# A change to a kernel

A Trainium2 kernel in raw Bass. Each change is traced through the code before it is run; then its result is given, and at the end why.

## The kernel

This version passes the check below. Parts that the changes do not touch are left out, as marked.

~~~python
import numpy as np
import concourse.bass as bass
from concourse import mybir
from concourse.alu_op_type import AluOpType as ALU
ACT = mybir.ActivationFunctionType
F32 = mybir.dt.float32
U32 = mybir.dt.uint32
I32 = mybir.dt.int32
F32R = mybir.dt.float32r
AX = mybir.AxisListType
P = 128
LN_EPS = 1e-5
MASKED = -3.0e38
class SbufMap:
    def __init__(self, nc):
        self.nc = nc
        self.at = -(-nc.sbuf_base // 32) * 32
    def region(self, nbytes):
        start, self.at = self.at, self.at + -(-nbytes // 32) * 32
        assert self.at <= self.nc.sbuf_usable_end, self.at
        return start
    def tensor(self, name, shape, dtype=F32):
        return self.inside([self.region(4 * int(np.prod(shape[1:]))), None], name, shape, dtype)
    def inside(self, cursor, name, shape, dtype=F32):
        nbytes = -(-4 * int(np.prod(shape[1:])) // 32) * 32
        t = self.nc.alloc_sbuf_tensor_at(name, shape, dtype, offset=cursor[0])
        cursor[0] += nbytes
        assert cursor[1] is None or cursor[0] <= cursor[1], name
        return t
def build(nc, x, ctxT, wqT, wkvT, woT, gateT, guT, dnT, sguT, sdnT, out):
    NB, SQ, H = x.shape
    L = ctxT.shape[0]
    C = H // P
    HD = 32
    NH = H // HD
    R = P // HD
    E = guT.shape[0]
    F = dnT.shape[1]
    FS = sdnT.shape[0]
    T = NB * SQ
    TOPK = 2
# ... lines 42 to 110 stand in the diff
    rowsum = sb("rowsum", [SQ, R, C])
    rrow = sb("rrow", [SQ, R, C])
    bn1, mv1, var1, rstd1 = (sb(n, [SQ, NB, k]) for n, k in (("bn1", 6), ("mv1", 2), ("var1", 1), ("rstd1", 1)))
    bn2, mv2, var2, rstd2 = (sb(n, [SQ, NB, k]) for n, k in (("bn2", 6), ("mv2", 2), ("var2", 1), ("rstd2", 1)))
    minus_half = sb("minus_half", [SQ, 1])
    sb = lambda name, shape, dtype=F32: m.inside(keep, name, shape, dtype)
    tri = sb("tri", [SQ, SQ])
    ones = sb("ones", [SQ, P])
# ... lines 119 to 122 left out
    rt = lambda name: sb(name, [SQ, NB, E])
# ... lines 124 to 127 left out
    picked = sb("picked", [SQ, NB + 1, E])
    before = sb("before", [SQ, NB + 1, E])
    count = sb("count", [P, E])
# ... lines 131 to 139 left out
    eid_f = sb("eid_f", [1, NT])
    eid = m.inside(small, "eid", [1, NT], I32)
    bank = [nc.alloc_psum_tensor(f"bank{i}", [P, 512], F32) for i in range(8)]
    S = bank[0:4]
    A, B, CC, D = bank[4:8]
# ... lines 145 to 158 stand in the diff
    def chunked(b, n=H):
        return b[0:SQ, 0:n]
    def wait_alone(eng, sem, value):
        eng.wait_ge(sem, value)
        eng.nop(nofuse=True)
    with nc.Block() as block:
        @block.sync
        def _(sp):
            sp.dma_start(ctx[:, :, :], ctxT[:, :, 0:SQ]).then_inc(s["ctx"], 16)
            sp.dma_start(xres[:, 0, :], x[0]).then_inc(s["x0"], 16)
            sp.dma_start(w_kv[:, :], wkvT).then_inc(s["wkv"], 16)
            sp.dma_start(xres[:, 1:NB, :], x[1:NB].rearrange("b q d -> q b d")).then_inc(s["xrest"], 16)
# ... lines 171 to 180 stand in the diff
                k2 = F // P * P
                at = w_dn[:, e * DN:(e + 1) * DN].rearrange("p (k d) -> p k d", d=H)
# ... lines 183 to 202 stand in the diff
                sp.dma_start(ys_dram[bass.ds(i * P, P), :], y_sb[:, :]).then_inc(s["yst"], 16)
            load_x(0)
            for i in (1, 2):
                sp.wait_ge(s["Tx"], i)
                load_x(i)
            with sp.Fori(3, NT) as i:
                sp.wait_ge(s["Tx"], i)
                load_x(i)
                sp.wait_ge(s["ey"], i - 2)
                store_y(i - 3)
            for i in range(NT - 3, NT):
                sp.wait_ge(s["ey"], i + 1)
                store_y(i)
            for b in range(NB):
                sp.wait_ge(s["fin"], b + 1)
                sp.dma_start(out[b], xres[:, b, :]).then_inc(s["out"], 16)
            sp.wait_ge(s["out"], 16 * NB)
        @block.gpsimd
        def _(pool):
# ... lines 222 to 235 left out
            def rstd(n, stats, var, rs, mv, own_sem, done):
# ... lines 237 to 239 left out
                pool.tensor_tensor(rs[:, n, :], var[:, n, :], minus_half[:, :], ALU.pow).then_inc(s[done], 1)
            for n in range(NB):
                rstd(n, "st1", var1, rstd1, mv1, "rs1a", "rs1b")
            pool.wait_ge(s["wo"], 16)
            pool.tensor_copy(w_o2[0][:, :, :], w_o[:, :, :]).then_inc(s["wo_hi"], 1)
            pool.wait_ge(s["wo_hi"], 1)
            pool.tensor_tensor(w_o2[1][:, :, :], w_o[:, :, :], w_o2[0][:, :, :].bitcast(F32), ALU.subtract)\
                .then_inc(s["wo_lo"], 1)
# ... lines 248 to 256 left out
            own(pool.iota(thresh[:, :, :], [[0, E], [P, T // P]], base=0, channel_multiplier=0,
                          allow_small_or_imprecise_dtypes=True))
            own(pool.iota(tile_no[:, :, :], [[1, NT], [0, E]], base=0, channel_multiplier=0,
                          allow_small_or_imprecise_dtypes=True))
# ... lines 261 to 276 stand in the diff
                last = w_dn[0:w, bass.ds(e * DN + 2 * H, H)]
                if not first:
                    pool.wait_ge(s["edn"], len(FK) * i)
# ... lines 280 to 282 left out
                    .then_inc(s["dn_lo2"], 1)
                wait_alone(pool, s["dn_hi"], 2 * (i + 1))
                pool.tensor_tensor(dn2[1][:, 1, :], w_dn[:, bass.ds(e * DN + H, H)], dn2[0][:, 1, :].bitcast(F32),
# ... lines 286 to 293 stand in the diff
            pool.wait_ge(s["pad"], 2)
            dn_parts(0, first=True)
            with pool.Fori(1, NT) as i:
                dn_parts(i)
            pool.wait_ge(s["yst"], 16 * NT)
            for b in range(NB):
                for k in range(TOPK):
                    pool.indirect_dma_start(
                        out=y_tok[:, b, k, :], out_offset=None, in_=ys_dram[:, :],
                        in_offset=bass.IndirectOffsetOnAxis(ap=slot_i[:, k, b:b + 1], axis=0)).then_inc(s_gat[b], 16)
        @block.tensor
        def _(pe):
            def transposes(dst, src):
                for c in range(C):
                    ins = pe.transpose(dst[:, c * SQ:(c + 1) * SQ], src[:, c * P:(c + 1) * P], ident[0:SQ, 0:SQ])
                return ins
            def product(dst, terms, start=True, stop=True):
                passes = [(a[i], b[j]) for a, b in terms for i, j in ((1, 0), (0, 1), (0, 0))]
                for n, (a, b) in enumerate(passes):
                    ins = pe.matmul(dst, a, b, start=start and n == 0, stop=stop and n == len(passes) - 1)
                return ins
            def both(pair, *at):
                return tuple(t[at] for t in pair)
            every = slice(None)
            def t1(n, bank_):
                pe.wait_ge(s["xn"], n + 1)
                transposes(bank_, xn[n % 2]).then_inc(s["T1"], 1)
# ... lines 321 to 323 left out
            def k_proj(k, j, bank_):
                product(bank_[:, 0:W], [(both(w_kv2, every, slice(j * P, (j + 1) * P)),
                                         both(ctx2, every, slice(k * BLK, (k + 1) * BLK), every))]).then_inc(s["K"], 1)
# ... lines 327 to 329 left out
            def out_proj(n, first, last):
                pe.wait_ge(s["oT_hi"], n + 1)
                pe.wait_ge(s["oT_lo"], n + 1)
                ins = product(D[0:SQ, :], [(both(oT, every, c, every), both(w_o2, every, c, every))
                                           for c in range(first, last)], first == 0, last == C)
                if last == C:
# ... lines 336 to 342 stand in the diff
                pe.wait_ge(s["KT"], C * (k + 1))
                for c in range(C):
                    for r in range(R):
                        rows = slice(HD * r, HD * (r + 1))
                        ins = pe.matmul(S[r][0:SQ, c * SQ:(c + 1) * SQ], qT[k][rows, c, cols], kT[k][rows, c, cols],
                                        start=True, stop=True)
                        if c == C - 1:
                            ins.then_inc(s["S"], 1)
# ... lines 351 to 363 left out
            for n in range(BLK, NB):
                pe.wait_ge(s["QT"], n - BLK + 1)
                t1(n, bank[n])
            pe.wait_ge(s["xnT_hi"], BLK + 1)
            pe.wait_ge(s["xnT_lo"], BLK + 1)
# ... lines 369 to 371 left out
            def fill(j):
                q_proj(1, j, D)
                k_proj(1, j, CC)
            fill(0)
            for b in range(NB):
# ... lines 377 to 384 stand in the diff
                        pe.wait_ge(s["x1"], b - 1)
                    pe.wait_ge(s["KT"], C + b + 1)
                    if b >= 1:
# ... lines 388 to 399 stand in the diff
                        ins = pe.transpose((A, B)[r % 2][0:SQ, c * SQ:(c + 1) * SQ], prob[r][:, c, :],
                                           ident[0:SQ, 0:SQ])
                    ins.then_inc(s["PT"], 1)
                    if b >= 1 and r == 1:
                        pe.wait_ge(s["QT"], C * NBLK if b >= C - 1 else C + b + 2)
                        if b >= 2:
                            pe.wait_ge(s["x1"], b - 1)
                        if b == 1:
                            pe.wait_ge(s["wo_hi"], 1)
                            pe.wait_ge(s["wo_lo"], 1)
# ... lines 410 to 412 left out
                pe.wait_ge(s["KT"], C * NBLK if b >= C - 1 else C + b + 2)
                for h in range(NH):
                    r, c = h % R, h // R
                    if c == 0:
                        pe.wait_ge(s["probT"], R * b + r + 1)
                    ins = pe.matmul(CC[HD * r:HD * (r + 1), c * SQ:(c + 1) * SQ], v_sb[:, h * HD:(h + 1) * HD],
                                    probT[r][:, c, :], start=True, stop=True)
                ins.then_inc(s["O"], 1)
                if b + 1 < NB:
                    v_proj(b + 1)
# ... lines 423 to 470 stand in the diff
                for c in range(C):
                    pe.wait_ge(s["gu_hi"], C * i + c + 1)
                    pe.wait_ge(s["gu_lo"], C * i + c + 1)
                    for n, (x_, w_) in enumerate(((0, 1), (0, 0), (1, 0))):
                        for dst, f0 in ((S[0], 0), (S[1], F)):
                            ins = pe.matmul(dst[:, 0:F], xsT[x_][:, c, :], gu2[w_][:, c, f0:f0 + F],
                                            start=c == 0 and n == 0, stop=c == C - 1 and n == 2)
                    ins.then_inc(s["eg"], 1)
            def t_x(i):
                pe.wait_ge(s["xin"], 16 * i + 16)
                for c in range(C):
                    ins = pe.transpose(S[2][:, c * P:(c + 1) * P], xs_in[:, c * P:(c + 1) * P], ident[:, :])
                ins.then_inc(s["Tx"], 1)
            def down(i):
                pe.wait_ge(s["aT_hi"], i + 1)
                pe.wait_ge(s["aT_lo"], i + 1)
                for j in range(len(FK)):
# ... lines 488 to 492 left out
                    product(A[:, :], [(both(actT_e, every, j, every), both(dn2, every, j, every))],
                            j == 0, j == len(FK) - 1).then_inc(s["edn"], 1)
            def t_act(i):
                pe.wait_ge(s["eact"], i + 1)
# ... lines 497 to 506 stand in the diff
            gate_up(1)
            t_x(2)
            down(0)
            t_act(1)
            with pe.Fori(2, NT - 1) as i:
# ... lines 512 to 517 left out
            pe.wait_ge(s["ey"], NT - 2)
            down(NT - 2)
            t_act(NT - 1)
            pe.wait_ge(s["ey"], NT - 1)
            down(NT - 1)
        @block.scalar
        def _(act):
            def copy_out(dst, src, sem):
                act.activation(dst, src, ACT.Copy).then_inc(s[sem], 1)
            def as_chunks(b, w=SQ, p=P):
                return b[0:p, 0:C * w].rearrange("p (c q) -> p c q", c=C)
            def hi(dst, src, sem):
                copy_out(dst, src, sem)
            def put_xnT(n, bank_):
                act.wait_ge(s["T1"], n + 1)
                at = n % BLK * SQ
# ... lines 534 to 537 left out
            def put_kT(k, j, bank_):
                act.wait_ge(s["K"], C * k + j + 1)
                copy_out(kT[k][:, j, :], bank_[:, 0:W], "KT")
            def put_v(n):
                act.wait_ge(s["V"], n + 1)
# ... lines 543 to 549 stand in the diff
                    act.wait_ge(s["PT"], R * (b - 1) + r + 1)
                for c in range(C):
                    ins = act.activation(prob[r][:, c, :], score[r][:, c, :], ACT.Exp, bias=negmax[:, r, c:c + 1],
                                         accum_out=rowsum[:, r, c:c + 1])
                ins.then_inc(s["exp"], 1)
            def put_pT(b, r):
                act.wait_ge(s["PT"], R * b + r + 1)
                copy_out(probT[r][:, :, :], as_chunks((A, B)[r % 2], p=SQ), "probT")
            act.wait_ge(s["ctx"], 16)
            hi(ctx2[0][:, :, :], ctx[:, :, :], "ctx_hi")
            act.wait_ge(s["wkv"], 16)
# ... lines 561 to 563 left out
            act.wait_ge(s["wq"], 16)
# ... lines 565 to 574 left out
            put_kT(1, 0, CC)
            for b in range(NB):
                if 1 <= b + 1 < C:
                    put_qT(1, b + 1, D)
# ... lines 579 to 584 stand in the diff
                    if b + 1 < NB:
                        exps(b + 1, r // 2)
                act.wait_ge(s["O"], b + 1)
                hi(oT[0][:, :, :], as_chunks(CC), "oT_hi")
                if b + 1 < NB:
# ... lines 590 to 607 stand in the diff
            def expert(i):
                return act.value_load(eid[0:1, bass.ds(i, 1)], min_val=0, max_val=E - 1)
            def gu_hi(e, i, c, first=False):
# ... lines 611 to 613 left out
            def dn_hi(e, i, first=False):
                for j in range(2):
                    if not first:
                        act.wait_ge(s["edn"], len(FK) * (i - 1) + j + 1)
                    hi(dn2[0][:, j, :], w_dn[:, bass.ds(e * DN + j * H, H)], "dn_hi")
            def silu(i):
                act.wait_ge(s["eg"], C * (i + 1))
                act.activation(silu_e[:, :], S[0][:, 0:F], ACT.Silu).then_inc(s["esil"], 1)
            def put_y(i, wait=True):
                act.wait_ge(s["edn"], len(FK) * (i + 1))
# ... lines 624 to 629 left out
            def step(i, first=False, second=False):
# ... lines 631 to 635 left out
                gu_hi(e_next, i + 1, C - 1)
                dn_hi(e, i, first=first)
# ... lines 638 to 649 stand in the diff
                step(i)
            silu(NT - 1)
            dn_hi(expert(NT - 1), NT - 1)
            put_y(NT - 2)
# ... lines 654 to 656 left out
        def _(dve):
            def stats(n, bn, mv, own_sem, done):
                dve.bn_stats(bn[:, n, :], xres[:, n, :]).then_inc(s[own_sem], 1)
                dve.wait_ge(s[own_sem], n + 1)
# ... lines 661 to 667 stand in the diff
                hi_, lo_ = (t[at] for t in parts)
                dve.tensor_tensor(lo_, src, hi_.bitcast(F32), ALU.subtract).then_inc(s[sem], 1)
            def as_chunks(b, w=SQ):
                return b[:, 0:C * w].rearrange("p (c q) -> p c q", c=C)
            def stats1(n):
                stats(n, bn1, mv1, "bs1", "st1")
# ... lines 674 to 680 stand in the diff
            def add_attention(n):
                dve.wait_ge(s["op"], n + 1)
                dve.tensor_tensor(xres[:, n, :], xres[:, n, :], D[0:SQ, :], ALU.add).then_inc(s["x1"], 1)
# ... lines 684 to 693 stand in the diff
                                         in0=S[r][0:SQ, 0:C * SQ], scalar=SCALE,
                                         in1=mask[:, :, :].rearrange("p c k -> p (c k)"),
                                         op0=ALU.mult, op1=ALU.add).then_inc(s["ms"], 1)
                dve.wait_ge(s["ms"], R * b + r + 1)
                dve.tensor_reduce(negmax[:, r, :], score[r][:, :, :], AX.X, ALU.max, negate=True)\
                   .then_inc(s["mask"], 1)
            def normalised(b, r):
                dve.wait_ge(s["exp"], R * b + r + 1)
                dve.reciprocal(rrow[:, r, :], rowsum[:, r, :]).then_inc(s["rr"], 1)
                dve.wait_ge(s["rr"], R * b + r + 1)
# ... lines 704 to 706 left out
            whole = slice(None)
            dve.wait_ge(s["x0"], 16)
            stats1(0)
            dve.wait_ge(s["ctx"], 16)
            lo(ctx2, ctx[:, :, :], "ctx_hi", 1, "ctx_lo", (whole, whole, whole))
            apply1(0)
            dve.wait_ge(s["wkv"], 16)
# ... lines 714 to 742 left out
            for r in range(R):
                normalised(0, r)
            for b in range(NB):
# ... lines 746 to 751 stand in the diff
                    normalised(b + 1, 0)
                    normalised(b + 1, 1)
                if b >= 1:
                    apply2(b - 1)
                lo(oT, as_chunks(CC), "oT_hi", b + 1, "oT_lo", (whole, whole, whole))
                if b + 1 < NB:
# ... lines 758 to 773 stand in the diff
                ins.then_inc(s["rtc"], 1)
                dve.wait_ge(s["rtc"], cnt[0])
            def over_e(v):
                return v.unsqueeze(2).to_broadcast([SQ, NB, E])
            def pick(p, top, first, oh):
                link(dve.tensor_reduce(top, p[:, :, :], AX.X, ALU.max))
                link(dve.tensor_tensor(eq[:, :, :], p[:, :, :], over_e(top), ALU.is_equal))
# ... lines 781 to 790 stand in the diff
            link(dve.tensor_reduce(lsum[:, :], pexp[:, :, :], AX.X, ALU.add))
            link(dve.reciprocal(lrec[:, :], lsum[:, :]))
            link(dve.tensor_tensor(prb[:, :, :], pexp[:, :, :], over_e(lrec[:, :]), ALU.mult))
# ... lines 794 to 797 left out
            link(dve.tensor_tensor(picked[:, 0:NB, :], oh1[:, :, :], oh2[:, :, :], ALU.add))
            for b in range(NB):
                last = dve.tensor_tensor(before[:, b + 1, :], before[:, b, :], picked[:, b, :], ALU.add)
# ... lines 801 to 809 stand in the diff
            link(dve.tensor_tensor(tilesb[:, :, :], tiles[:, :].unsqueeze(1).to_broadcast([P, E, E]),
# ... lines 811 to 817 stand in the diff
            with nc.allow_low_precision(reason="slots are whole numbers under 2^24, exact in both types"):
                dve.tensor_reduce(slot_i[:, 0, :], slot1[:, :, :], AX.X, ALU.add).then_inc(s["pos"], 1)
                dve.tensor_reduce(slot_i[:, 1, :], slot2[:, :, :], AX.X, ALU.add).then_inc(s["pos"], 1)
            link(dve.tensor_tensor(started[:, :, :], tile_no[:, :, :], base[0:1, :].unsqueeze(1).to_broadcast([1, NT, E]),
# ... lines 822 to 829 stand in the diff
                return dve.value_load(eid[0:1, bass.ds(i, 1)], min_val=0, max_val=E - 1)
            def gu_lo(e, i, c):
                lo(gu2, w_gu[:, bass.ds(e * GU + c * 2 * F, 2 * F)], "gu_hi", C * i + c + 1, "gu_lo", (whole, c, whole))
            def dn_lo(e, i):
                lo(dn2, w_dn[:, bass.ds(e * DN, H)], "dn_hi", 2 * i + 1, "dn_lo", (whole, 0, whole))
            def expert_act(i):
                dve.wait_ge(s["esil"], i + 1)
                dve.tensor_tensor(act_e[:, 0:F], S[1][:, 0:F], silu_e[:, :], ALU.mult).then_inc(s["eact"], 1)
# ... lines 838 to 892 left out
~~~

## The check

Each version is built for the chip and then run in the instruction-level simulator with its race detector on. The run must end, and the outputs must be finite and agree with the reference within bounds. A version can fail by a data race, a semaphore race, a deadlock, NaN or inf, wrong values, a read of memory that it has not written, or a refusal by the build. The simulator fills memory that was never written with NaN and refuses most reads of bytes that still belong to an earlier tile.

## Change 1, to the kernel above

~~~diff
--- before.py
+++ after.py
@@ -42,69 +42,80 @@
     NT = (TOPK * T + E * (P - 1)) // P
     FK = [(k, min(P, F - k)) for k in range(0, F, P)]
     FSK = [(k, min(P, FS - k)) for k in range(0, FS, P)]
-    NQ = 4
-    TQ = T // NQ
-    BQ = NB // NQ
+    NJ = len(FSK)
     SCALE = float(np.float32(1.0) / np.sqrt(np.float32(HD)))
-    assert L == P and NT == 21 and NB == 8 and R == 4 and TQ == BQ * SQ
+    assert L == P and NT == 21 and NB == 8 and R == 4
     m = SbufMap(nc)
     GU, DN = C * 2 * F, len(FK) * H
     w_exp_at = m.region(4 * E * (GU + DN))
     w_gu = nc.alloc_sbuf_tensor_at("w_gu", [P, E * GU], F32, offset=w_exp_at)
     w_dn = nc.alloc_sbuf_tensor_at("w_dn", [P, E * DN], F32, offset=w_exp_at + 4 * E * GU)
-    w_shared_at = m.region(4 * (C * 2 * FS + len(FSK) * H))
-    shared = [w_shared_at, m.at]
-    w_sgu = m.inside(shared, "w_sgu", [P, C, 2 * FS])
-    att2 = list(shared)
-    w_sdn = m.inside(shared, "w_sdn", [P, len(FSK), H])
+    shared_at = m.region(4 * 2 * (C * 2 * F + len(FK) * H))
+    shared_end = m.at
     xres = m.tensor("xres", [SQ, NB, H])
-    x2nT_at = m.region(4 * C * T)
-    x2nT = nc.alloc_sbuf_tensor_at("x2nT", [P, C, T], F32, offset=x2nT_at)
+    x2T_at = m.region(4 * C * T)
     ident = m.tensor("ident", [P, P])
-    w_gate = m.tensor("w_gate", [P, C, E])
     small = [m.at, nc.sbuf_usable_end]
+    def loaded_and_split(cursor, name, shape):
+        at = cursor[0]
+        raw = m.inside(cursor, name, shape)
+        lo = nc.alloc_sbuf_tensor_at(name + "_lo", shape, F32R, offset=at)
+        return raw, (m.inside(cursor, name + "_hi", shape, F32R), lo)
+    w_gate, w_gate2 = loaded_and_split(small, "w_gate", [P, C, E])
     BLK = 4
     NBLK = NB // BLK
     W = BLK * SQ
-    att = [w_exp_at, w_shared_at]
-    def loaded_and_split(name, shape):
-        at = att[0]
-        raw = m.inside(att, name, shape)
-        lo = nc.alloc_sbuf_tensor_at(name + "_lo", shape, F32R, offset=at)
-        return raw, (m.inside(att, name + "_hi", shape, F32R), lo)
-    w_q, w_q2 = loaded_and_split("w_q", [P, C, H])
-    w_kv, w_kv2 = loaded_and_split("w_kv", [P, 2 * H])
-    w_o, w_o2 = loaded_and_split("w_o", [P, C, H])
-    ctx, ctx2 = loaded_and_split("ctx", [P, NB, SQ])
+    sh = [shared_at, shared_end]
+    w_sg, w_sg2 = zip(*(loaded_and_split(sh, f"w_sg{i}", [P, C, 2 * P]) for i in range(2)))
+    sg_end = sh[0]
+    act_at = shared_end - 2 * 4 * 2 * H - 3 * 4 * W
+    act_s, act_s2, silu_s = [None] * NBLK, [None] * NBLK, [None] * NBLK
+    act0_at = small[0]
+    for t, cursor in enumerate((small, [act_at, shared_end])):
+        act_s[t], act_s2[t] = loaded_and_split(cursor, f"act_s{t}", [P, W])
+        silu_s[t] = m.inside(cursor, f"silu_s{t}", [P, W])
+    sh = [shared_end - 2 * 4 * 2 * H, shared_end]
+    w_sd, w_sd2 = zip(*(loaded_and_split(sh, f"w_sd{i}", [P, H]) for i in range(2)))
+    lgT = m.inside(small, "lgT", [E, T])
+    att = [w_exp_at, shared_at]
+    wq_at = att[1] - 2 * 4 * C * H
+    w_q, w_q2 = loaded_and_split([wq_at, att[1]], "w_q", [P, C, H])
+    w_kv, w_kv2 = loaded_and_split(att, "w_kv", [P, 2 * H])
+    w_o, w_o2 = loaded_and_split(att, "w_o", [P, C, H])
+    ctx, ctx2 = loaded_and_split(att, "ctx", [P, NB, SQ])
     mask = m.inside(att, "mask", [SQ, C, SQ])
     xn = [m.inside(att, f"xn{i}", [SQ, H]) for i in range(2)]
     xnT = (m.inside(att, "xnT_hi", [P, C, W], F32R), m.inside(att, "xnT_lo", [P, C, W], F32R))
     qT = [m.inside(att, f"qT{i}", [P, C, W]) for i in range(NBLK)]
     kT = [m.inside(att, f"kT{i}", [P, C, W]) for i in range(NBLK)]
     v_sb = m.inside(att, "v_sb", [SQ, H])
-    score = [m.inside(att2, f"score{r}", [SQ, C, SQ]) for r in range(R)]
+    score_at = [sg_end, shared_end - 2 * 4 * 2 * H]
+    score = [m.inside(score_at, f"score{r}", [SQ, C, SQ]) for r in range(R)]
     prob = [m.inside(att, f"prob{r}", [SQ, C, SQ]) for r in range(R)]
     probT = [m.inside(att, f"probT{r}", [SQ, C, SQ]) for r in range(R)]
-    oT = (m.inside(att2, "oT_hi", [P, C, SQ], F32R), m.inside(att2, "oT_lo", [P, C, SQ], F32R))
-    keep = [att[0], w_shared_at]
+    oT = tuple(nc.alloc_sbuf_tensor_at(f"oT_{part}", [P, C, SQ], F32R, offset=at)
+               for part, at in (("hi", act0_at), ("lo", act0_at + 4 * W)))
+    x2T = (nc.alloc_sbuf_tensor_at("x2T_hi", [P, C, T], F32R, offset=x2T_at),
+           nc.alloc_sbuf_tensor_at("x2T_lo", [P, C, T], F32R, offset=wq_at))
+    keep = [att[0], wq_at]
     keep_from = keep[0]
-    x2n = m.inside(keep, "x2n", [SQ, H])
-    x2n_all = m.inside(keep, "x2n_all", [SQ, NB, H])
-    loop = [x2nT_at, x2nT_at + 4 * C * T]
+    x2n = m.inside(keep, "x2n", [SQ, NB, H])
+    dn_end = [w_exp_at + 4 * (E * GU + (e + 1) * DN) for e in range(E)]
+    n_early = sum(end <= keep_from for end in dn_end)
+    n_late = sum(end > wq_at for end in dn_end)
+    loop = [x2T_at, x2T_at + 4 * C * T]
     pair = lambda cursor, name, shape: tuple(m.inside(cursor, f"{name}_{part}", shape, F32R) for part in ("hi", "lo"))
     xsT = pair(loop, "xsT", [P, C, P])
     silu_e = m.inside(loop, "silu_e", [P, F])
     act_e = m.inside(loop, "act_e", [P, len(FK) * P])
     actT_e = pair(loop, "actT_e", [P, len(FK), P])
     y_sb = m.inside(loop, "y_sb", [P, H])
-    parts = [w_shared_at, w_shared_at + 4 * (C * 2 * FS + len(FSK) * H)]
+    parts = [shared_at, shared_end]
     gu2 = pair(parts, "gu", [P, C, 2 * F])
     dn2 = pair(parts, "dn", [P, len(FK), H])
-    gath = [w_shared_at, m.at]
+    gath = [shared_at, shared_end]
     y_tok = m.inside(gath, "y_tok", [SQ, NB, TOPK, H])
     sb = lambda name, shape, dtype=F32: m.inside(small, name, shape, dtype)
-    silu_s = [sb(f"silu_s{i}", [P, TQ]) for i in range(2)]
-    actT_s = sb("actT_s", [P, len(FSK), TQ])
     xs_in = sb("xs_in", [P, H])
     zeros = xs_in
     negmax = sb("negmax", [SQ, R, C])
@@ -145,14 +156,14 @@
     xs_dram = nc.dram_tensor("xs_dram", [NT * P, H], F32, kind="Internal")
     ys_dram = nc.dram_tensor("ys_dram", [NT * P, H], F32, kind="Internal")
     names = (
-        "x0 xrest wq wkv wo wgate ctx sgu sdnw we "
+        "x0 xrest wq wkv wo wgate ctx wsg0 wsg1 wsd0 wsd1 we we_late "
         "const zt sel zero "
-        "ctx_hi ctx_lo wkv_hi wkv_lo wq_hi wq_lo wo_hi wo_lo "
+        "ctx_hi ctx_lo wkv_hi wkv_lo wq_hi wq_lo wo_hi wo_lo wg_hi wg_lo wsg_hi wsg_lo wsd_hi wsd_lo "
         "bs1 st1 rs1a rs1b xn T1 xnT_hi xnT_lo Q QT K KT V Vs "
         "S ms mask exp rr prob PT probT O oT_hi oT_lo "
-        "op x1 bs2 st2 rs2a rs2b x2n cp T2 x2T "
-        "lg rt rtc lexp trip rank pos scat "
-        "sg ssil sact sdn sres "
+        "op x1 bs2 st2 rs2a rs2b x2n T2 x2T_hi x2T_lo "
+        "lgT lgs lg rt rtc lexp trip rank pos scat "
+        "sg ssil sact sact_hi sact_lo sdn sres "
         "pad pad_act xin Tx xs_hi xs_lo gu_hi gu_lo dn_hi dn_hi2 dn_lo dn_lo2 eg esil eact Ta aT_hi aT_lo edn ey yst fin out").split()
     s = {n: nc.alloc_semaphore(f"s_{n}") for n in names}
     s_gat = [nc.alloc_semaphore(f"s_gat{b}") for b in range(NB)]
@@ -171,10 +182,20 @@
             sp.dma_start(w_q[:, :, :], wqT.rearrange("(c p) d -> p c d", p=P)).then_inc(s["wq"], 16)
             sp.dma_start(w_o[:, :, :], woT.rearrange("(c p) d -> p c d", p=P)).then_inc(s["wo"], 16)
             sp.dma_start(w_gate[:, :, :], gateT).then_inc(s["wgate"], 16)
+            def load_sg(j):
+                k, w = FSK[j]
+                for n in range(2):
+                    sp.dma_start(w_sg[j % 2][:, :, n * w:(n + 1) * w], sguT[:, :, n * FS + k:n * FS + k + w])\
+                        .then_inc(s[f"wsg{j % 2}"], 16)
+            def load_sd(j):
+                k, w = FSK[j]
+                sp.dma_start(w_sd[j % 2][0:w, :], sdnT[k:k + w, :]).then_inc(s[f"wsd{j % 2}"], 16)
+            for j in range(2):
+                load_sg(j)
+                load_sd(j)
             sp.wait_ge(s["zt"], 1)
             sp.dma_start(xs_dram[:, :].rearrange("(n p) d -> p n d", p=P),
                          zeros[:, :].unsqueeze(1).to_broadcast([P, NT, H])).then_inc(s["zero"], 16)
-            sp.dma_start(w_sgu[:, :, :], sguT).then_inc(s["sgu"], 16)
             def load_gu(e, sem):
                 sp.dma_start(w_gu[:, e * GU:(e + 1) * GU], guT[e].rearrange("p c f -> p (c f)")).then_inc(sem, 16)
             def load_dn(e, sem):
@@ -183,20 +204,36 @@
                 sp.dma_start(at[:, 0:k2 // P, :],
                              dnT[e, 0:k2, :].rearrange("(k p) d -> p k d", p=P)).then_inc(sem, 16)
                 sp.dma_start(at[0:F - k2, k2 // P, :], dnT[e, k2:F, :]).then_inc(sem, 16)
-            n_early = sum(w_exp_at + 4 * (E * GU + (e + 1) * DN) <= keep_from for e in range(E))
             sp.wait_ge(s["op"], NB)
-            whole = FS // P * P
-            sp.dma_start(w_sdn[:, 0:whole // P, :],
-                         sdnT[0:whole, :].rearrange("(k p) d -> p k d", p=P)).then_inc(s["sdnw"], 16)
-            sp.dma_start(w_sdn[0:FS - whole, whole // P, :], sdnT[whole:FS, :]).then_inc(s["sdnw"], 16)
-            for e in range(E):
+            def next_sg(j):
+                sp.wait_ge(s["sg"], NBLK * (j - 1))
+                load_sg(j)
+            def next_sd(j):
+                sp.wait_ge(s["sdn"], NB * (j - 1))
+                load_sd(j)
+            for e in range(0, 2):
+                load_gu(e, s["we"])
+            next_sg(2)
+            for e in range(2, 5):
+                load_gu(e, s["we"])
+            next_sg(3)
+            next_sd(2)
+            for e in range(5, E):
                 load_gu(e, s["we"])
             for e in range(n_early):
                 load_dn(e, s["we"])
+            next_sg(4)
+            next_sd(3)
+            next_sg(5)
+            next_sd(4)
             sp.wait_ge(s["pos"], 3)
             sp.wait_ge(s["scat"], 16 * TOPK * NB)
-            for e in range(n_early, E):
+            for e in range(n_early, E - n_late):
                 load_dn(e, s["we"])
+            next_sd(5)
+            sp.wait_ge(s["sg"], NBLK * NJ)
+            for e in range(E - n_late, E):
+                load_dn(e, s["we_late"])
             def load_x(i):
                 sp.dma_start(xs_in[:, :], xs_dram[bass.ds(i * P, P), :]).then_inc(s["xin"], 16)
             def store_y(i):
@@ -261,16 +298,14 @@
             pool.memset(before[:, 0:1, :], 0.0).then_inc(s["const"], 1)
             for n in range(NB):
                 rstd(n, "st2", var2, rstd2, mv2, "rs2a", "rs2b")
-                pool.wait_ge(s["x2n"], n + 1)
-                pool.tensor_copy(x2n_all[:, n, :], x2n[:, :]).then_inc(s["cp"], 1)
             pool.wait_ge(s["zero"], 16)
-            pool.wait_ge(s["cp"], NB)
+            pool.wait_ge(s["x2n"], NB)
             pool.wait_ge(s["pos"], 2)
             for b in range(NB):
                 for k in range(TOPK):
                     pool.indirect_dma_start(
                         out=xs_dram[:, :], out_offset=bass.IndirectOffsetOnAxis(ap=slot_i[:, k, b:b + 1], axis=0),
-                        in_=x2n_all[:, b, :], in_offset=None).then_inc(s["scat"], 16)
+                        in_=x2n[:, b, :], in_offset=None).then_inc(s["scat"], 16)
             def dn_parts(i, first=False):
                 e = pool.value_load(eid[0:1, bass.ds(i, 1)], min_val=0, max_val=E - 1)
                 w = FK[-1][1]
@@ -286,8 +321,9 @@
                                    ALU.subtract).then_inc(s["dn_lo2"], 1)
             assert len(FK) == 3
             pool.wait_ge(s["pos"], 3)
-            pool.wait_ge(s["we"], 16 * 3 * E)
-            pool.wait_ge(s["sdn"], NB)
+            pool.wait_ge(s["we"], 16 * (3 * E - 2 * n_late))
+            pool.wait_ge(s["we_late"], 16 * 2 * n_late)
+            pool.wait_ge(s["sdn"], NB * NJ)
             rest = FK[-1][1]
             for t in (dn2[0], dn2[1]):
                 pool.memset(t[rest:P, len(FK) - 1, :].bitcast(F32), 0.0).then_inc(s["pad"], 1)
@@ -336,7 +372,9 @@
                     ins.then_inc(s["op"], 1)
             def t2(n):
                 pe.wait_ge(s["x2n"], n + 1)
-                transposes(B, x2n).then_inc(s["T2"], 1)
+                for c in range(C):
+                    ins = pe.transpose(B[:, c * SQ:(c + 1) * SQ], x2n[:, n, c * P:(c + 1) * P], ident[0:SQ, 0:SQ])
+                ins.then_inc(s["T2"], 1)
             def scores(b):
                 k, cols = b // BLK, slice(b % BLK * SQ, (b % BLK + 1) * SQ)
                 pe.wait_ge(s["QT"], C * (k + 1))
@@ -377,8 +415,6 @@
                 if b + 1 < NB:
                     pe.wait_ge(s["mask"], R * (b + 1))
                     scores(b + 1)
-                if b >= 2:
-                    t2(b - 2)
                 if 1 <= b + 1 < C:
                     pe.wait_ge(s["QT"], C + b + 1)
                     if b >= 2:
@@ -388,12 +424,15 @@
                         pe.wait_ge(s["oT_hi"], b)
                         pe.wait_ge(s["oT_lo"], b)
                     fill(b + 1)
+                if b >= 2:
+                    t2(b - 2)
                 for r in range(R):
                     pe.wait_ge(s["prob"], R * b + r + 1)
                     if r == 0:
                         pe.wait_ge(s["Vs"], b + 1)
                     if r == 1 and b >= 2:
-                        pe.wait_ge(s["x2T"], b - 1)
+                        pe.wait_ge(s["x2T_hi"], b - 1)
+                        pe.wait_ge(s["x2T_lo"], b - 1)
                     if r >= 2:
                         pe.wait_ge(s["probT"], R * b + r - 1)
                     for c in range(C):
@@ -423,48 +462,79 @@
             t2(NB - 2)
             pe.wait_ge(s["x1"], NB - 1)
             out_proj(NB - 1, 0, C)
-            def shared_block(q):
-                for j, (k, w) in enumerate(FSK):
-                    n = len(FSK) * q + j
-                    G, U = S[j % 2], S[2 + j % 2]
-                    if j >= 2:
-                        wait_alone(pe, s["sact"], n - 1)
-                    for dst, f0 in ((G, k), (U, FS + k)):
-                        for c in range(C):
-                            ins = pe.matmul(dst[0:w, 0:TQ], w_sgu[:, c, f0:f0 + w], x2nT[:, c, bass.ds(q * TQ, TQ)],
-                                            start=c == 0, stop=c == C - 1)
-                    ins.then_inc(s["sg"], 1)
-                pe.wait_ge(s["sdnw"], 32)
-                for t in range(BQ):
-                    dst = (A, D)[t]
-                    for j, (k, w) in enumerate(FSK):
-                        if t == 0:
-                            pe.wait_ge(s["sact"], len(FSK) * q + j + 1)
-                        ins = pe.matmul(dst[0:SQ, :], actT_s[0:w, j, t * SQ:(t + 1) * SQ], w_sdn[0:w, j, :],
-                                        start=j == 0, stop=j == len(FSK) - 1)
-                    ins.then_inc(s["sdn"], 1)
-            pe.wait_ge(s["sgu"], 16)
+            def shared_gu(j, t):
+                k, w = FSK[j]
+                n = NBLK * j + t
+                dst = (S[2 * t], S[2 * t + 1])
+                if t == 0:
+                    pe.wait_ge(s["wsg_hi"], j + 1)
+                    pe.wait_ge(s["wsg_lo"], j + 1)
+                if j >= 1:
+                    pe.wait_ge(s["sact"], n - NBLK + 1)
+                cols = slice(t * W, (t + 1) * W)
+                for f0 in range(0, 2 * w, P):
+                    ins = product(dst[f0 // P][:, 0:W], [(both(w_sg2[j % 2], every, c, slice(f0, f0 + P)),
+                                                          both(x2T, every, c, cols)) for c in range(C)])
+                ins.then_inc(s["sg"], 1)
+            out_bank = (B, CC, D, A)
+            def shared_down(j, t):
+                k, w = FSK[j]
+                pe.wait_ge(s["wsd_hi"], j + 1)
+                pe.wait_ge(s["wsd_lo"], j + 1)
+                pe.wait_ge(s["sact_hi"], NBLK * j + t + 1)
+                pe.wait_ge(s["sact_lo"], NBLK * j + t + 1)
+                for i in range(BLK):
+                    n = NB * j + t * BLK + i
+                    if n >= BLK:
+                        pe.wait_ge(s["sres"], n - BLK + 1)
+                    if n == BLK - 1:
+                        pe.wait_ge(s["rt"], 1)
+                    if n == NB + BLK - 1:
+                        pe.wait_ge(s["pos"], 2)
+                    product(out_bank[i][0:SQ, :], [(both(act_s2[t], slice(0, w), slice(i * SQ, (i + 1) * SQ)),
+                                                    both(w_sd2[j % 2], slice(0, w), every))]).then_inc(s["sdn"], 1)
+            def logits(t):
+                product((CC, D)[t][0:E, 0:W], [(both(w_gate2, every, c, every), both(x2T, every, c, slice(t * W, (t + 1) * W)))
+                                               for c in range(C)]).then_inc(s["lgT"], 1)
             pe.wait_ge(s["mask"], R * NB)
-            pe.wait_ge(s["x2T"], NB - 1)
+            shared_gu(0, 0)
+            pe.wait_ge(s["x2T_hi"], NB - 1)
+            pe.wait_ge(s["x2T_lo"], NB - 1)
+            t2(NB - 1)
+            pe.wait_ge(s["oT_lo"], NB)
+            pe.wait_ge(s["wg_hi"], 1)
+            pe.wait_ge(s["wg_lo"], 1)
+            logits(0)
+            pe.wait_ge(s["x2T_hi"], NB)
+            pe.wait_ge(s["x2T_lo"], NB)
+            shared_gu(0, 1)
             pe.wait_ge(s["x1"], NB)
-            t2(NB - 1)
-            shared_block(0)
-            pe.wait_ge(s["x2T"], NB)
-            pe.wait_ge(s["wgate"], 16)
+            logits(1)
+            shared_gu(1, 0)
+            pe.wait_ge(s["lgs"], NBLK)
             for b in range(NB):
-                for c in range(C):
-                    ins = pe.matmul(B[0:SQ, b * E:(b + 1) * E], x2nT[:, c, b * SQ:(b + 1) * SQ], w_gate[:, c, :],
-                                    start=c == 0, stop=c == C - 1)
+                ins = pe.transpose(A[0:SQ, b * E:(b + 1) * E], lgT[:, b * SQ:(b + 1) * SQ], ident[0:E, 0:E])
             ins.then_inc(s["lg"], 1)
-            pe.wait_ge(s["sres"], BQ)
-            shared_block(1)
+            shared_down(0, 0)
+            shared_gu(1, 1)
+            shared_down(0, 1)
+            shared_gu(2, 0)
             pe.wait_ge(s["trip"], 1)
-            pe.matmul(B[0:SQ, 0:NB * E], tri[:, :], picked[:, 0:NB, :], start=True, stop=False)
-            pe.matmul(B[0:SQ, 0:NB * E], ones[:, 0:SQ], before[:, 0:NB, :], start=False, stop=True).then_inc(s["rank"], 1)
-            pe.matmul(CC[:, 0:E], ones[:, :], before[:, NB, :], start=True, stop=True).then_inc(s["rank"], 1)
-            with pe.Fori(2, NQ) as q:
-                pe.wait_ge(s["sres"], BQ * q)
-                shared_block(q)
+            pe.wait_ge(s["sres"], NB)
+            pe.matmul(A[0:SQ, 0:NB * E], tri[:, :], picked[:, 0:NB, :], start=True, stop=False)
+            pe.matmul(A[0:SQ, 0:NB * E], ones[:, 0:SQ], before[:, 0:NB, :], start=False, stop=True).then_inc(s["rank"], 1)
+            pe.matmul(A[:, NB * E:(NB + 1) * E], ones[:, :], before[:, NB, :], start=True, stop=True)\
+                .then_inc(s["rank"], 1)
+            shared_down(1, 0)
+            shared_gu(2, 1)
+            shared_down(1, 1)
+            for j in range(3, NJ):
+                shared_gu(j, 0)
+                shared_down(j - 1, 0)
+                shared_gu(j, 1)
+                shared_down(j - 1, 1)
+            shared_down(NJ - 1, 0)
+            shared_down(NJ - 1, 1)
             def gate_up(i):
                 pe.wait_ge(s["xs_hi"], i + 1)
                 pe.wait_ge(s["xs_lo"], i + 1)
@@ -497,10 +567,10 @@
                 for j in range(len(FK)):
                     ins = pe.transpose(S[3][:, j * P:(j + 1) * P], act_e[:, j * P:(j + 1) * P], ident[:, :])
                 ins.then_inc(s["Ta"], 1)
-            pe.wait_ge(s["sres"], NB)
             t_x(0)
             gate_up(0)
             t_x(1)
+            pe.wait_ge(s["sres"], NB * NJ)
             pe.wait_ge(s["pad"], 2)
             pe.wait_ge(s["pad_act"], 1)
             t_act(0)
@@ -543,7 +613,15 @@
                 copy_out(v_sb[:, :], A[0:SQ, :], "Vs")
             def put_x2T(n):
                 act.wait_ge(s["T2"], n + 1)
-                copy_out(x2nT[:, :, n * SQ:(n + 1) * SQ], as_chunks(B), "x2T")
+                hi(x2T[0][:, :, n * SQ:(n + 1) * SQ], as_chunks(B), "x2T_hi")
+            def sg_hi(j):
+                act.wait_ge(s[f"wsg{j % 2}"], 32 * (j // 2 + 1))
+                w2 = 2 * FSK[j][1]
+                hi(w_sg2[j % 2][0][:, :, 0:w2], w_sg[j % 2][:, :, 0:w2], "wsg_hi")
+            def sd_hi(j):
+                act.wait_ge(s[f"wsd{j % 2}"], 16 * (j // 2 + 1))
+                w = FSK[j][1]
+                hi(w_sd2[j % 2][0][0:w, :], w_sd[j % 2][0:w, :], "wsd_hi")
             def exps(b, r):
                 act.wait_ge(s["mask"], R * b + r + 1)
                 if b >= 1:
@@ -579,6 +657,12 @@
                     put_kT(1, b + 1, CC)
                 if b >= 2:
                     put_x2T(b - 2)
+                if b < 2:
+                    sg_hi(b)
+                    sd_hi(b)
+                if b == 2:
+                    act.wait_ge(s["wgate"], 16)
+                    hi(w_gate2[0][:, :, :], w_gate[:, :, :], "wg_hi")
                 for r in range(0, R, 2):
                     put_pT(b, r)
                     put_pT(b, r + 1)
@@ -590,18 +674,46 @@
                     put_v(b + 1)
                     exps(b + 1, 2)
                     exps(b + 1, 3)
-            def shared_silu(q):
-                for j, (k, w) in enumerate(FSK):
-                    act.wait_ge(s["sg"], len(FSK) * q + j + 1)
-                    act.activation(silu_s[j % 2][0:w, :], S[j % 2][0:w, 0:TQ], ACT.Silu).then_inc(s["ssil"], 1)
+            def shared_silu(j, t):
+                w = FSK[j][1]
+                act.wait_ge(s["sg"], NBLK * j + t + 1)
+                act.activation(silu_s[t][0:w, :], S[2 * t][0:w, 0:W], ACT.Silu).then_inc(s["ssil"], 1)
+            def shared_hi(j, t):
+                w = FSK[j][1]
+                n = NBLK * j + t
+                if j >= 1:
+                    act.wait_ge(s["sdn"], NB * (j - 1) + BLK * (t + 1))
+                act.wait_ge(s["sact"], n + 1)
+                hi(act_s2[t][0][0:w, :], act_s[t][0:w, :], "sact_hi")
+            def put_logits(t):
+                act.wait_ge(s["lgT"], t + 1)
+                copy_out(lgT[:, t * W:(t + 1) * W], (CC, D)[t][0:E, 0:W], "lgs")
             put_x2T(NB - 2)
+            shared_silu(0, 0)
+            shared_hi(0, 0)
             put_x2T(NB - 1)
-            shared_silu(0)
+            put_logits(0)
+            shared_silu(0, 1)
+            shared_hi(0, 1)
+            put_logits(1)
+            sg_hi(2)
+            shared_silu(1, 0)
             act.wait_ge(s["rt"], 1)
             act.activation(pexp[:, :, :], logit[:, :, :], ACT.Exp).then_inc(s["lexp"], 1)
-            shared_silu(1)
-            with act.Fori(2, NQ) as q:
-                shared_silu(q)
+            shared_hi(1, 0)
+            shared_silu(1, 1)
+            shared_hi(1, 1)
+            sg_hi(3)
+            sd_hi(2)
+            for j in range(2, NJ):
+                shared_silu(j, 0)
+                shared_hi(j, 0)
+                shared_silu(j, 1)
+                shared_hi(j, 1)
+                if j + 2 < NJ:
+                    sg_hi(j + 2)
+                if j + 1 < NJ:
+                    sd_hi(j + 1)
             def xs_hi(i):
                 act.wait_ge(s["Tx"], i + 1)
                 hi(xsT[0][:, :, :], as_chunks(S[2], w=P), "xs_hi")
@@ -638,12 +750,13 @@
                 if not first:
                     put_y(i - 1, wait=not second)
                 aT_hi(i)
-            act.wait_ge(s["sdn"], NB)
             act.wait_ge(s["pos"], 3)
-            act.wait_ge(s["we"], 16 * 3 * E)
+            act.wait_ge(s["we"], 16 * (3 * E - 2 * n_late))
+            act.wait_ge(s["sdn"], NB * NJ)
             xs_hi(0)
             for c in range(C):
                 gu_hi(expert(0), 0, c, first=True)
+            act.wait_ge(s["we_late"], 16 * 2 * n_late)
             step(0, first=True)
             step(1, second=True)
             with act.Fori(2, NT - 1) as i:
@@ -661,7 +774,7 @@
                 dve.bn_aggr(mv[:, n, :], bn[:, n, :]).then_inc(s[done], 1)
             def apply(n, dst, mv, rs, ready, done):
                 dve.wait_ge(s[ready], n + 1)
-                dve.tensor_scalar(dst[:, :], xres[:, n, :], mv[:, n, 0:1], rs[:, n, :],
+                dve.tensor_scalar(dst, xres[:, n, :], mv[:, n, 0:1], rs[:, n, :],
                                   ALU.subtract, ALU.mult).then_inc(s[done], 1)
             def lo(parts, src, hi_sem, value, sem, at):
                 dve.wait_ge(s[hi_sem], value)
@@ -674,7 +787,7 @@
             def apply1(n):
                 if n >= 2:
                     dve.wait_ge(s["T1"], n - 1)
-                apply(n, xn[n % 2], mv1, rstd1, "rs1b", "xn")
+                apply(n, xn[n % 2][:, :], mv1, rstd1, "rs1b", "xn")
             def xnT_lo(n, bank_):
                 at = n % BLK * SQ
                 lo(xnT, as_chunks(bank_), "xnT_hi", n + 1, "xnT_lo", (slice(None), slice(None), slice(at, at + SQ)))
@@ -684,10 +797,15 @@
                 dve.wait_ge(s["x1"], n + 1)
                 stats(n, bn2, mv2, "bs2", "st2")
             def apply2(n):
-                if n >= 1:
-                    dve.wait_ge(s["cp"], n)
-                    dve.wait_ge(s["T2"], n)
-                apply(n, x2n, mv2, rstd2, "rs2b", "x2n")
+                apply(n, x2n[:, n, :], mv2, rstd2, "rs2b", "x2n")
+            def x2T_lo(n):
+                lo(x2T, as_chunks(B), "x2T_hi", n + 1, "x2T_lo", (slice(None), slice(None), slice(n * SQ, (n + 1) * SQ)))
+            def sg_lo(j):
+                at = (slice(None), slice(None), slice(0, 2 * FSK[j][1]))
+                lo(w_sg2[j % 2], w_sg[j % 2][at], "wsg_hi", j + 1, "wsg_lo", at)
+            def sd_lo(j):
+                at = (slice(0, FSK[j][1]), slice(None))
+                lo(w_sd2[j % 2], w_sd[j % 2][at], "wsd_hi", j + 1, "wsd_lo", at)
             def masked(b, r):
                 dve.wait_ge(s["S"], R * b + r + 1)
                 dve.scalar_tensor_tensor(out=score[r][:, :, :].rearrange("p c k -> p (c k)"),
@@ -746,6 +864,13 @@
                 if b + 1 < NB:
                     for r in range(R):
                         masked(b + 1, r)
+                if b >= 2:
+                    x2T_lo(b - 2)
+                if b < 2:
+                    sg_lo(b)
+                    sd_lo(b)
+                if b == 2:
+                    lo(w_gate2, w_gate[:, :, :], "wg_hi", 1, "wg_lo", (whole, whole, whole))
                 if b >= 1:
                     add_attention(b - 1)
                 if b + 1 < NB:
@@ -758,16 +883,23 @@
                     normalised(b + 1, 2)
                     normalised(b + 1, 3)
             add_attention(NB - 1)
+            x2T_lo(NB - 2)
             apply2(NB - 1)
-            def shared_act(q):
-                for j, (k, w) in enumerate(FSK):
-                    dve.wait_ge(s["ssil"], len(FSK) * q + j + 1)
-                    dve.tensor_tensor(actT_s[0:w, j, :], S[2 + j % 2][0:w, 0:TQ], silu_s[j % 2][0:w, :], ALU.mult)\
-                       .then_inc(s["sact"], 1)
-                for t in range(BQ):
-                    dve.wait_ge(s["sdn"], BQ * q + t + 1)
-                    at = xres[:, bass.ds(q * BQ + t, 1), :].rearrange("q b d -> q (b d)")
-                    dve.tensor_tensor(at, at, (A, D)[t][0:SQ, :], ALU.add).then_inc(s["sres"], 1)
+            def shared_act(j, t):
+                k, w = FSK[j]
+                n = NBLK * j + t
+                dve.wait_ge(s["ssil"], n + 1)
+                if j >= 1:
+                    dve.wait_ge(s["sdn"], NB * (j - 1) + BLK * (t + 1))
+                up = S[2 * t + 1][0:w, 0:W] if 2 * w > P else S[2 * t][w:2 * w, 0:W]
+                dve.tensor_tensor(act_s[t][0:w, :], up, silu_s[t][0:w, :], ALU.mult).then_inc(s["sact"], 1)
+                lo(act_s2[t], act_s[t][0:w, :], "sact_hi", n + 1, "sact_lo", (slice(0, w), whole))
+            def add_shared(j, t):
+                for i in range(BLK):
+                    b = t * BLK + i
+                    dve.wait_ge(s["sdn"], NB * j + b + 1)
+                    dve.tensor_tensor(xres[:, b, :], xres[:, b, :], (B, CC, D, A)[i][0:SQ, :], ALU.add)\
+                       .then_inc(s["sres"], 1)
             cnt = [0]
             def link(ins):
                 cnt[0] += 1
@@ -781,10 +913,13 @@
                 link(dve.tensor_tensor(cand[:, :, :], eq[:, :, :], down8[:, :, :], ALU.mult))
                 link(dve.tensor_reduce(first[:, :], cand[:, :, :], AX.X, ALU.max))
                 link(dve.tensor_tensor(oh[:, :, :], down8[:, :, :], over_e(first[:, :]), ALU.is_equal))
-            shared_act(0)
+            shared_act(0, 0)
+            x2T_lo(NB - 1)
+            shared_act(0, 1)
+            sg_lo(2)
             dve.wait_ge(s["lg"], 1)
             dve.wait_ge(s["const"], 4)
-            lg = B[0:SQ, 0:NB * E].rearrange("p (b e) -> p b e", e=E)
+            lg = A[0:SQ, 0:NB * E].rearrange("p (b e) -> p b e", e=E)
             link(dve.tensor_reduce(lmax[:, :], lg, AX.X, ALU.max))
             dve.tensor_tensor(logit[:, :, :], lg, over_e(lmax[:, :]), ALU.subtract).then_inc(s["rt"], 1)
             dve.wait_ge(s["lexp"], 1)
@@ -801,9 +936,14 @@
                 if b < NB - 1:
                     link(last)
             last.then_inc(s["trip"], 1)
-            shared_act(1)
+            add_shared(0, 0)
+            shared_act(1, 0)
+            add_shared(0, 1)
+            shared_act(1, 1)
+            sg_lo(3)
+            sd_lo(2)
             dve.wait_ge(s["rank"], 2)
-            link(dve.tensor_copy(count[:, :], CC[:, 0:E]))
+            link(dve.tensor_copy(count[:, :], A[:, NB * E:(NB + 1) * E]))
             link(dve.tensor_tensor(overs[:, :, :], count[:, :].unsqueeze(2).to_broadcast([P, E, T // P]),
                                    thresh[:, :, :], ALU.is_gt))
             link(dve.tensor_reduce(tiles[:, :], overs[:, :, :], AX.X, ALU.add))
@@ -811,7 +951,7 @@
                                    below[:, :, :], ALU.mult))
             link(dve.tensor_reduce(base[:, :], tilesb[:, :, :], AX.X, ALU.add))
             link(dve.scalar_tensor_tensor(out=slot[:, :, :], in0=base[0:SQ, :].unsqueeze(1).to_broadcast([SQ, NB, E]),
-                                          scalar=float(P), in1=B[0:SQ, 0:NB * E].rearrange("p (b e) -> p b e", e=E),
+                                          scalar=float(P), in1=A[0:SQ, 0:NB * E].rearrange("p (b e) -> p b e", e=E),
                                           op0=ALU.mult, op1=ALU.add))
             link(dve.tensor_tensor(slot1[:, :, :], slot[:, :, :], oh1[:, :, :], ALU.mult))
             link(dve.tensor_tensor(slot2[:, :, :], slot[:, :, :], oh2[:, :, :], ALU.mult))
@@ -822,8 +962,16 @@
                                    ALU.is_ge))
             link(dve.tensor_reduce(eid_f[:, :], started[:, :, :], AX.X, ALU.add))
             dve.tensor_scalar(eid[:, :], eid_f[:, :], -1.0, None, ALU.add).then_inc(s["pos"], 1)
-            with dve.Fori(2, NQ) as q:
-                shared_act(q)
+            for j in range(2, NJ):
+                for t in range(NBLK):
+                    add_shared(j - 1, t)
+                    shared_act(j, t)
+                if j + 2 < NJ:
+                    sg_lo(j + 2)
+                if j + 1 < NJ:
+                    sd_lo(j + 1)
+            add_shared(NJ - 1, 0)
+            add_shared(NJ - 1, 1)
             def xs_lo(i):
                 lo(xsT, as_chunks(S[2], P), "xs_hi", i + 1, "xs_lo", (whole, whole, whole))
             def expert(i):
~~~

### Trace

1. Hunks in order.
- `w_q` moves to the tail of the expert area, `score` and `oT` move, and `x2n` becomes [SQ, NB, H].
- Semaphores: `wsg*`, `wsd*`, `we_late`, `x2T_hi/lo`, `sact_hi/lo`, `lgT`, `lgs` are new; `cp`, `sgu`, `sdnw` go.
- SP: chunk prefetch, interleaved expert loads, late `load_dn`.
- Pool: no copy of x2n; new waits.
- PE: `t2` moves after `fill`; `shared_gu`, `shared_down`, `logits` and rank use bank A.
- ACT and DVE: splits, `shared_act`, `add_shared`, changed order.

2. Shapes. D[0:SQ,:] is added to xres, so H=512, C=4. The old loop area (10752+4F bytes in 16T) makes T large. NT=21 and `y_tok` (32768 bytes inside shared) leave SQ=112, T=896, E=8 as the best fit; F near 352 and FS near 704 fit the old `parts` limit. NJ=6 is forced by `next_sg(5)`. The exact F and FS are not printed.

3. Does the layout fit? Taking F=352: GU+DN is 4352 words, so experts take 139264 bytes and shared 34816. `att` holds w_kv 8192, w_o 16384, ctx 7168, mask 1792, xn 4096, xnT, qT, kT 43008, v 2048, prob/probT 14336: 97024, below wq_at=122880. `keep` adds x2n 16384, ending at 113408, with 9472 left against 7424 before. `small` trades 7296 (w_gate, silu_s, actT_s) for 256+5376+3584=9216, growth 1920. The limit itself is not printed, so this stays a small risk.

4. Overlaps inside shared. w_sg takes 0..16384, score 16384..23552, act_s1 begins at 21248, w_sd at 26624. act_s1 overlaps score[2] and score[3]. First write: `shared_act(0, 1)` waits ssil≥2, which ACT gives after all `exps(7, r)`. Closed. oT_hi/oT_lo lie on act_s0 raw/hi, each 4W=16·SQ bytes. The first write waits ssil≥1, from sg≥1, issued on PE after `out_proj(NB - 1)`; the Trainium skill states matmuls complete in program order. Closed.

5. x2T_lo lies on w_q. Could `x2T_lo(0)` at b=2 overwrite w_q2 while `fill(3)` runs q_proj(1,3)? It waits x2T_hi≥1, which needs T2≥1, and `t2(b - 2)` now follows `fill(b + 1)` on PE. By the same matmul order, the fill has finished. x2T is 14336 bytes in 16384. Closed by the moved block.

6. The `t2` transposes in bank B now have two readers, ACT and DVE. In the loop, r==1 with b>=2 waits both x2T_hi and x2T_lo ≥ b-1; `t2(NB - 1)` waits both at 7, and shared_gu(0,1) waits both at 8 before shared_down writes B. DVE issues `x2T_lo(b-2)` before `add_attention(b-1)`, so PE's r==1 wait does not circle through op. At b=2, x2n≥1 came from apply2(0) at b=1.

7. Prefetch at b<2. ACT waits wsg≥32 (two DMAs) and wsd≥16; SP issues these before its zt wait. `load_sg(2)` waits sg≥2, after both readers of slot 0, and PE had waited wsg_hi/lo, so the raw and split accesses are done. Next target is 64. No later increment can meet the wait for 32, because it depends on that use.

8. PE tail banks. CC for logits(0): oT_lo≥8 covers its reads. D for logits(1): x1≥8. The lg transposes go to A after lgs≥2. shared_down(0,0): n=0 B, n=1 CC, n=2 D (lgs closes both), n=3 A waits rt≥1, incremented by the last DVE read of lg. n=4..7 wait sres 1..4. Rank waits sres≥8, so A from n=7 has been read. The third rank matmul's start clears bits in A, but the earlier group is finished and data are kept: columns 64..71 beside 0..63. n=11 writes A again and waits pos≥2, after count and slot reads. Closed.

9. Deadlock in the tail? DVE: act(0,0), x2T_lo(7), act(0,1), sg_lo(2), routing, trip, add(0,0), act(1,0), add(0,1), act(1,1), sg_lo(3), sd_lo(2), rank. ACT's sg_hi(2) needs only sg≥2. sact_hi(3) comes after lexp with sdn≥4. add(0,1) needs sdn 8: shared_down(0,1) needs sres≤4, supplied by add(0,0). sd_lo(2) needs wsd0≥32: SP's `next_sd(2)` waits sdn≥8 after sg≥4, both met before rank. PE gu(2,0) waits sact≥3 and wsg 3. Rank then runs and pos arrives. No cycle.

10. Middle trip j=3: gu(3,0) waits sact≥5 from act(2,0), which waits sdn≥12; down(2,1) n=20 waits sres≥17 from add(2,0), behind sg_lo(4) and sd_lo(3), needing sg≥6 and sdn≥16, both past. Last: `next_sd(5)` waits sdn≥32, pos≥3 and scat; Pool scatters after pos≥2 and x2n≥8. down(5) follows, then 48 sdn in all and sres 48. Consistent.

11. Expert loads. With F=352, dn_end 0 is 96256≤97024, n_early=1; e=5,6,7 pass 122880, n_late=3. Early loads stop before x2n; the middle ones wait pos≥3 and scat; late ones wait sg≥12, the last x2T read. Counts: we 16·(24-6), we_late 16·6, matching ACT and Pool. xsT on x2T_hi waits sdn≥48. `t_x(0)` now runs before the sres wait, but writes S[2], whose last reader preceded sact_lo≥12, which PE waited for. A waits sres≥48 before `down(0)`.

12. Last chunk. With w≤64, one 128-column matmul gives gate in rows 0..w and up in w..2w of S[2t]. `up` reads PSUM from partition w and silu_s from 0. Are starts legal? The compiler check in the Trainium skill concerns two SBUF inputs in different quadrants; here one input is PSUM. FS=704 gives w=64, a quadrant start, and exactly 128 columns, so no unwritten weights are read. An odd w such as 42 would start off a quadrant; the code's own pad memset at `rest` also starts at such a remainder, so that shape would be at issue already. 64<w<128 would give wrong rows, but the old region sizes make w≤64 likely.

13. Operands. The hi/lo pairs are F32R, written by ACT copy and DVE subtract as elsewhere; transposes of lgT use ident[0:E,0:E] with E partitions. ACT and DVE read PSUM, Pool does not.

14. Weighing. No ordering fault was found. The riskiest new access is x2T_lo over w_q, closed by `t2` following `fill`. What remains is the unprinted F, FS and space limit. A pass is forecast.

Verdict before the run: it passes the check (chance of passing: 75 in 100).

### Result

The version passed the check.

## Why change 1 passed

A near version failed with a semaphore race:

~~~text
SemaphoreRace: Activation (I-2403) waits for semaphore $107 s_wsg >= 32, which can be met by SP (I-185) (incremented it to 16), SP (I-186) (incremented it to 32) and also by SP (I-188) (incremented it to 48), SP (I-189) (incremented it to 64): on hardware the wait may pass after either.
~~~

From that version to this one (the hunks that bear on the fault; 5 others are left out):

~~~diff
--- before.py
+++ after.py
@@ -157,5 +157,5 @@
     ys_dram = nc.dram_tensor("ys_dram", [NT * P, H], F32, kind="Internal")
     names = (
-        "x0 xrest wq wkv wo wgate ctx wsg wsd we we_late "
+        "x0 xrest wq wkv wo wgate ctx wsg0 wsg1 wsd0 wsd1 we we_late "
         "const zt sel zero "
         "ctx_hi ctx_lo wkv_hi wkv_lo wq_hi wq_lo wo_hi wo_lo wg_hi wg_lo wsg_hi wsg_lo wsd_hi wsd_lo "
@@ -187,8 +187,8 @@
                 for n in range(2):
                     sp.dma_start(w_sg[j % 2][:, :, n * w:(n + 1) * w], sguT[:, :, n * FS + k:n * FS + k + w])\
-                        .then_inc(s["wsg"], 16)
+                        .then_inc(s[f"wsg{j % 2}"], 16)
             def load_sd(j):
                 k, w = FSK[j]
-                sp.dma_start(w_sd[j % 2][0:w, :], sdnT[k:k + w, :]).then_inc(s["wsd"], 16)
+                sp.dma_start(w_sd[j % 2][0:w, :], sdnT[k:k + w, :]).then_inc(s[f"wsd{j % 2}"], 16)
             for j in range(2):
                 load_sg(j)
@@ -616,9 +616,9 @@
                 hi(x2T[0][:, :, n * SQ:(n + 1) * SQ], as_chunks(B), "x2T_hi")
             def sg_hi(j):
-                act.wait_ge(s["wsg"], 32 * (j + 1))
+                act.wait_ge(s[f"wsg{j % 2}"], 32 * (j // 2 + 1))
                 w2 = 2 * FSK[j][1]
                 hi(w_sg2[j % 2][0][:, :, 0:w2], w_sg[j % 2][:, :, 0:w2], "wsg_hi")
             def sd_hi(j):
-                act.wait_ge(s["wsd"], 16 * (j + 1))
+                act.wait_ge(s[f"wsd{j % 2}"], 16 * (j // 2 + 1))
                 w = FSK[j][1]
                 hi(w_sd2[j % 2][0][0:w, :], w_sd[j % 2][0:w, :], "wsd_hi")
~~~

The easiest place to break is the first wait for a prefetched weight slice. SP runs `for j in range(2): load_sg(j); load_sd(j)` with no wait between chunks, so four `w_sg` DMAs can be in flight together.

The near version counted all four on one `s["wsg"]`. Its message says that Activation's wait for 32 can be met by SP I-185 and I-186, or also by I-188 and I-189. These are likely the two halves of chunk 0 and of chunk 1. The Trainium skill's DMA page gives the same rule: DMAs in flight that share a semaphore can fill each other's count, so each in-flight slot needs its own.

Here the increment is `s[f"wsg{j % 2}"]` and the wait is `32 * (j // 2 + 1)`, so chunk 1 counts on `wsg1`. Reuse of `wsg0` is held back by `sp.wait_ge(s["sg"], NBLK * (j - 1))`: chunk 2 needs `sg` at 2. PE reaches that only after `wsg_hi` at 1, which follows Activation's wait for 32. Chunk 3 needs `sg` at 4 in the same way.

`wsd0` and `wsd1` are split alike, and `next_sd(2)` waits for `sdn` at 8. The message did not name `wsd`; a failure there is not run.

The trace in hindsight. The forecast was right. Step 7 came nearest: it tied `load_sg(2)` to `sg` at 2 and through `wsg_hi` back to the wait for 32. It worked slot 0 only; slot 1 closes the same way with `sg` at 4. It did not say that chunk 1, in flight beside chunk 0, counts on `wsg1`, which is the point on which the near version failed.

Step 12 argues falsely that "that shape would be at issue already": `rest` is `FK[-1][1]`, the remainder of F, while `w` comes from `FSK`, the remainder of FS. With the trace's sizes they are 96 and 64. Step 1, read literally, puts `shared_gu` and `logits` on bank A; the code writes them to `S` and to CC and D.

The sums in steps 3, 4 and 11 recount correctly for F=352, SQ=112 and E=8, but F, FS, SQ and E are inferred, not printed. The pass settles that the layout fits and that the last chunk is accepted at the shapes used. It does not confirm those numbers, and chip behaviour is not run.

To carry over. When a change prefetches into two alternating slots, check that slots whose loads are in flight together and are waited for separately have their own DMA semaphores, and that a slot's reload is ordered after the earlier wait on its semaphore or after the increments which that wait counted.
